# A change to a kernel

A Trainium2 kernel in Tile for eight cores. Each change is traced through the code before it is run; then its result is given, and at the end why.

## The inputs

From the reference program:

~~~python
kernel_name = 'mk_cond_seq_d1_seqx_r2_1c16f7'
~~~

The reference program's inputs, by name, type and shape, before any split over the cores:

~~~text
x: bfloat16 [16, 512, 512]
condB_gatescore: bfloat16 [16]
L0_cond_Wq: bfloat16 [512, 512]
L0_cond_bq: bfloat16 [512]
L0_cond_Wk: bfloat16 [512, 512]
L0_cond_bk: bfloat16 [512]
L0_cond_Wv: bfloat16 [512, 512]
L0_cond_bv: bfloat16 [512]
L0_cond_Wo: bfloat16 [512, 512]
L0_cond_bo: bfloat16 [512]
L0_cond_W1: bfloat16 [512, 2048]
L0_cond_b1: bfloat16 [2048]
L0_cond_W2: bfloat16 [2048, 512]
L0_cond_b2: bfloat16 [512]
L0_cond_gamma1: bfloat16 [512]
L0_cond_beta1: bfloat16 [512]
L0_cond_gamma2: bfloat16 [512]
L0_cond_beta2: bfloat16 [512]
~~~

## The kernel

This version passes the check below.

~~~python
from concourse import mybir
import concourse.bass as bass
import concourse.tile as tile
from concourse.masks import make_identity
from concourse.libnrt import PhysicalAddress, get_dma_mask_from_physical, logical_to_physical_core_id
BF = mybir.dt.bfloat16
F32 = mybir.dt.float32
I32 = mybir.dt.int32
ALU = mybir.AluOpType
ACT = mybir.ActivationFunctionType
AX = mybir.AxisListType
P = 128
T = 512
C = 512
H = 16
DH = 32
FF = 2048
NB = 2
NT = 4
KC = 4
KF = 16
EPS = 1e-5
SCALE = 1.0 / (32.0 ** 0.5)
BOUND = 75.0
OFF = (0, 512, 896, 1152)
WID = (512, 384, 256, 128)
def input_shard_spec():
    ax = ("core_a", "core_b", "hbm")
    return {"x": (ax, None, None), "condB_gatescore": (ax,)}
def kernel(tc, ins, outs):
    nc = tc.nc
    W = {k[len("L0_cond_"):]: v for k, v in ins.items() if k.startswith("L0_cond_")}
    x_in, g_in = ins["x"], ins["condB_gatescore"]
    out = outs[0]
    with (
        tc.sbuf_pool(name="const", bufs=1) as cp,
        tc.sbuf_pool(name="wts", bufs=1) as wp,
        tc.sbuf_pool(name="act", bufs=1) as ap_,
        tc.sbuf_pool(name="work", bufs=2) as wk,
        tc.sbuf_pool(name="small", bufs=4) as sm,
        tc.psum_pool(name="ps_s", bufs=2) as ps_s,
        tc.psum_pool(name="ps_c", bufs=1) as ps_c,
        tc.psum_pool(name="ps_m", bufs=3) as ps_m,
    ):
        at_cm = tc.sbuf_pool(name="attn", bufs=1)
        at = at_cm.__enter__()
        xs = [[ap_.tile([P, C], BF, name=f"x{b}{i}") for i in range(NT)] for b in range(NB)]
        for i in range(NT):
            nc.sync.dma_start(out=xs[0][i][:], in_=x_in[0, i * P:(i + 1) * P, :])
        def load_w(nme, kc, n, eng):
            t = (at if nme in ("Wq", "Wk", "Wv") else wp).tile([P, kc, n], BF, name=f"w_{nme}")
            eng.dma_start(out=t[:], in_=W[nme].rearrange("(k p) n -> p k n", p=P))
            return t
        Wq = load_w("Wq", KC, C, nc.sync)
        Wk = load_w("Wk", KC, C, nc.sync)
        Wv = load_w("Wv", KC, C, nc.sync)
        vec = cp.tile([40, P], BF, name="vec")
        rows = {}
        r0 = 0
        for nme, n in (("gamma1", 4), ("beta1", 4), ("bq", 4), ("bk", 4), ("gamma2", 4), ("beta2", 4), ("b1", 16)):
            nc.gpsimd.dma_start(out=vec[r0:r0 + n, :], in_=W[nme].rearrange("(r p) -> r p", p=P))
            rows[nme] = r0
            r0 += n
        gate = cp.tile([P, NB], BF, name="gate")
        nc.gpsimd.dma_start(out=gate[:], in_=g_in[:].partition_broadcast(P))
        bvb = cp.tile([P, C], BF, name="bvb")
        nc.gpsimd.dma_start(out=bvb[:], in_=W["bv"][:].partition_broadcast(P))
        bob = cp.tile([P, C], BF, name="bob")
        nc.gpsimd.dma_start(out=bob[:], in_=W["bo"][:].partition_broadcast(P))
        b2b = cp.tile([P, C], BF, name="b2b")
        nc.gpsimd.dma_start(out=b2b[:], in_=W["b2"][:].partition_broadcast(P))
        for i in range(NT):
            nc.sync.dma_start(out=xs[1][i][:], in_=x_in[1, i * P:(i + 1) * P, :])
        Wo = load_w("Wo", KC, C, nc.sync)
        W1 = load_w("W1", KC, FF, nc.sync)
        W2 = load_w("W2", KF, C, nc.sync)
        ident = cp.tile([P, P], BF, name="ident")
        make_identity(nc, ident[:])
        nhalf = cp.tile([P, 1], F32, name="nhalf")
        nc.gpsimd.memset(nhalf[:], -0.5)
        sel = cp.tile([P, 4], BF, name="sel")
        nc.gpsimd.memset(sel[:], 0.0)
        for hh in range(4):
            nc.gpsimd.memset(sel[32 * hh:32 * hh + 32, hh:hh + 1], 1.0)
        ones16 = cp.tile([H, P], BF, name="ones16")
        nc.gpsimd.memset(ones16[:], 1.0)
        colv = cp.tile([P, 40], F32, name="colv")
        pt = ps_m.tile([P, 512], BF, name="pm")
        nc.tensor.transpose(pt[:, 0:40], vec[:], ident[0:40, 0:40])
        nc.vector.tensor_copy(colv[:], pt[:, 0:40])
        def col(nme, k):
            return colv[:, rows[nme] + k:rows[nme] + k + 1]
        gf = cp.tile([P, NB], F32, name="gf")
        nc.gpsimd.tensor_copy(gf[:], gate[:])
        omg = cp.tile([P, NB], F32, name="omg")
        nc.gpsimd.tensor_scalar(omg[:], gf[:], -1.0, 1.0, ALU.mult, ALU.add)
        QT = [at.tile([P, KC, T], BF, name=f"QT{b}") for b in range(NB)]
        KT = [at.tile([P, KC, T], BF, name=f"KT{b}") for b in range(NB)]
        V = [at.tile([P, NT, H, DH + 1], BF, name=f"V{b}") for b in range(NB)]
        ctx = [at.tile([P, NT, H, DH], BF, name=f"ctx{b}") for b in range(NB)]
        for b in range(NB):
            nc.gpsimd.memset(V[b][:, :, :, DH:DH + 1], 1.0)
        def layernorm(src, dst):
            st = sm.tile([P, 6], F32, name="bn_st")
            nc.vector.bn_stats(st[:], src)
            mv = sm.tile([P, 2], F32, name="bn_mv")
            nc.vector.bn_aggr(mv[:], st[:])
            ve = sm.tile([P, 1], F32, name="bn_ve")
            nc.gpsimd.tensor_scalar(ve[:], mv[:, 1:2], EPS, None, ALU.add)
            rs = sm.tile([P, 1], F32, name="bn_rs")
            nc.gpsimd.tensor_tensor(rs[:], ve[:], nhalf[:], ALU.pow)
            nc.vector.tensor_scalar(dst, src, mv[:, 0:1], rs[:], ALU.subtract, ALU.mult)
        def transpose_chunks(srcs, gname, bname, dst):
            def mk(k):
                def f():
                    p = ps_m.tile([P, 512], BF, name="pm")
                    for i in range(NT):
                        nc.tensor.transpose(p[:, i * P:(i + 1) * P], srcs[i][:, k * P:(k + 1) * P], ident[:])
                    nc.vector.tensor_scalar(dst[:, k, :], p[:], col(gname, k), col(bname, k), ALU.mult, ALU.add)
                return f
            return [mk(k) for k in range(KC)]
        safe_scale = [None] * NB
        bad_i = [None] * NB
        def qkv_chunks(b):
            st = {}
            def ln():
                st["xn"] = []
                for i in range(NT):
                    t = wk.tile([P, C], BF, name="xn", bufs=5)
                    layernorm(xs[b][i][:], t[:])
                    st["xn"].append(t)
                st["hT"] = wk.tile([P, KC, T], BF, name="hT", bufs=3)
                st["tr"] = transpose_chunks(st["xn"], "gamma1", "beta1", st["hT"])
            chunks = [(lambda k=k: st["tr"][k]()) for k in range(KC)]
            pend = []
            def sel_mm():
                which, g, sq = pend.pop(0)
                nrm = st["nrm"]
                for i in range(NT):
                    nc.tensor.matmul(nrm[:, i, which, 4 * g:4 * g + 4], lhsT=sq[:, i * P:(i + 1) * P], rhs=sel[:],
                                     start=True, stop=True)
            def qk(which, g):
                if which == 0 and g == 0:
                    st["nrm"] = ps_m.tile([P, NT, 2, H], F32, name="pm")
                Wm, bn, dst = ((Wq, "bq", QT[b]), (Wk, "bk", KT[b]))[which]
                hT = st["hT"]
                p = ps_m.tile([P, 512], F32, name="pm")
                for k in range(KC):
                    nc.tensor.matmul(p[:], lhsT=Wm[:, k, g * P:(g + 1) * P], rhs=hT[:, k, :],
                                     start=(k == 0), stop=(k == KC - 1))
                if b == 0 and which == 1:
                    nc.scalar.activation(dst[:, g, :], p[:], ACT.Identity, bias=col(bn, g))
                else:
                    nc.vector.tensor_scalar(dst[:, g, :], p[:], col(bn, g), None, ALU.add)
                sq = at.tile([P, T], BF, name="sq", bufs=3)
                if b == 0:
                    nc.scalar.activation(sq[:], p[:], ACT.Square, bias=col(bn, g))
                else:
                    nc.gpsimd.tensor_tensor(sq[:], dst[:, g, :], dst[:, g, :], ALU.mult)
                if len(pend) == 2:
                    sel_mm()
                pend.append((which, g, sq))
            def v(i):
                if i == 1:
                    while pend:
                        sel_mm()
                    nmx = sm.tile([P, 2, H], BF, name="nmx")
                    nc.vector.tensor_reduce(nmx[:], st["nrm"][:].rearrange("p i w h -> p w h i"), AX.X, ALU.max)
                    st["nmx"] = nmx
                if i == 2:
                    pt = ps_m.tile([P, 2, P], BF, name="pm")
                    for w in range(2):
                        nc.tensor.transpose(pt[0:H, w, :], st["nmx"][:, w, :], ident[:])
                    nmax = sm.tile([H, 2], F32, name="nmax")
                    nc.vector.tensor_reduce(nmax[:], pt[0:H], AX.X, ALU.max)
                    prod = sm.tile([H, 1], F32, name="nprod")
                    nc.vector.tensor_tensor(prod[:], nmax[:, 0:1], nmax[:, 1:2], ALU.mult)
                    bad = sm.tile([H, 1], BF, name="nbad")
                    nc.vector.tensor_scalar(bad[:], prod[:], (BOUND / SCALE) ** 2, None, ALU.is_gt)
                    st["bad"] = bad
                if i == 3:
                    pc = ps_m.tile([P, 512], F32, name="pm")
                    nc.tensor.matmul(pc[:, 0:1], lhsT=ones16[:], rhs=st["bad"][:], start=True, stop=True)
                    ss = cp.tile([P, 1], F32, name=f"safe{b}")
                    nc.vector.tensor_scalar(ss[:], pc[:, 0:1], 0.5, SCALE, ALU.is_lt, ALU.mult)
                    safe_scale[b] = ss
                    bi = cp.tile([1, 1], I32, name=f"bad{b}")
                    nc.vector.tensor_scalar(bi[:], pc[0:1, 0:1], 0.5, None, ALU.is_gt)
                    bad_i[b] = bi
                hT = st["hT"]
                p = ps_m.tile([P, 512], F32, name="pm")
                for k in range(KC):
                    nc.tensor.matmul(p[:], lhsT=hT[:, k, i * P:(i + 1) * P], rhs=Wv[:, k, :],
                                     start=(k == 0), stop=(k == KC - 1))
                nc.vector.tensor_tensor(V[b][:, i, :, 0:DH], p[:].rearrange("p (h d) -> p h d", h=H),
                                        bvb[:].rearrange("p (h d) -> p h d", h=H), ALU.add)
            chunks += [(lambda w=w, g=g: qk(w, g)) for w in range(2) for g in range(4)]
            chunks += [(lambda i=i: v(i)) for i in range(NT)]
            return ln, chunks
        last_exp = [None]
        last_mask = {}
        def after(inst, prev, why):
            tc.add_manual_dep(inst.ins, prev.ins.name,
                              mybir.DependencyInfo(mybir.DependencyClass.NoSync, mybir.DependencyReason.SCHED_ONLY),
                              reason=why)
        def attn_visits(b):
            pts = {}
            def score(p_, unit):
                g, pr = divmod(p_, 2)
                if unit[0] == 0:
                    pts[p_] = at.tile([P, 2, 1280], BF, name="pT", bufs=3)
                pt_ = pts[p_]
                s = ps_s.tile([P, 2, 512], F32, name="s")
                o0 = OFF[unit[0]]
                w = sum(WID[j] for j in unit)
                for j in unit:
                    for hh in range(2):
                        q = 32 * (2 * pr + hh)
                        o = OFF[j] - o0
                        nc.tensor.matmul(s[:, hh, o:o + WID[j]],
                                         lhsT=KT[b][q:q + 32, g, j * P:(j + 1) * P],
                                         rhs=QT[b][q:q + 32, g, j * P:T],
                                         start=True, stop=True)
                e = nc.scalar.activation(pt_[:, :, o0:o0 + w], s[:, :, 0:w], ACT.Exp, scale=safe_scale[b][:])
                last_exp[0] = e
                for j in unit:
                    blk = pt_[:, :, OFF[j]:OFF[j] + P]
                    last_mask[b, g] = nc.gpsimd.affine_select(out=blk, in_=blk, compare_op=ALU.is_ge, fill=0.0, base=0,
                                                              pattern=[[0, 2], [1, P]], channel_multiplier=-1)
            def av(p_):
                g, pr = divmod(p_, 2)
                pt_ = pts.pop(p_)
                c = ps_c.tile([P, NT, 2, DH + 1], F32, name="c")
                h0 = 4 * g + 2 * pr
                for i in range(NT):
                    for hh in range(2):
                        for j in range(i + 1):
                            o = OFF[j] + (i - j) * P
                            nc.tensor.matmul(c[:, i, hh, :], lhsT=pt_[:, hh, o:o + P], rhs=V[b][:, j, h0 + hh, :],
                                             start=(j == 0), stop=(j == i))
                r = sm.tile([P, NT, 2, 1], F32, name="rl")
                nc.vector.reciprocal(r[:], c[:, :, :, DH:DH + 1])
                nc.vector.tensor_tensor(ctx[b][:, :, h0:h0 + 2, :], c[:, :, :, 0:DH],
                                        r[:].broadcast_to([P, NT, 2, DH]), ALU.mult)
            vis = []
            for p_ in range(8):
                def va(p_=p_):
                    score(p_, (0,))
                    score(p_, (1,))
                def vb(p_=p_):
                    score(p_, (2, 3))
                    if p_ > 0:
                        av(p_ - 1)
                vis += [va, vb]
            return vis, lambda: av(7)
        def exact_attn(b):
            rv = nc.values_load(bad_i[b][:], min_val=0, max_val=1)
            with tc.If(rv > 0):
                for h in range(H):
                    g, q = h // 4, 32 * (h % 4)
                    for i in range(NT):
                        kw = (i + 1) * P
                        s = ps_m.tile([P, 512], F32, name="pm")
                        nc.tensor.matmul(s[:, 0:kw], lhsT=QT[b][q:q + 32, g, i * P:(i + 1) * P],
                                         rhs=KT[b][q:q + 32, g, 0:kw], start=True, stop=True)
                        sb = wk.tile([P, 512], F32, name="ex_s", bufs=1)
                        nc.vector.tensor_scalar(sb[:, 0:kw], s[:, 0:kw], SCALE, None, ALU.mult)
                        nc.gpsimd.affine_select(out=sb[:, i * P:kw], in_=sb[:, i * P:kw], compare_op=ALU.is_ge,
                                                fill=-3.0e38, base=0, pattern=[[-1, P]], channel_multiplier=1)
                        m = sm.tile([P, 1], F32, name="ex_m")
                        nc.vector.tensor_reduce(m[:], sb[:, 0:kw], AX.X, ALU.max)
                        nc.vector.tensor_scalar(sb[:, 0:kw], sb[:, 0:kw], m[:], -1.0e4, ALU.subtract, ALU.max)
                        pe = wk.tile([P, 512], BF, name="ex_p", bufs=1)
                        nc.scalar.activation(pe[:, 0:kw], sb[:, 0:kw], ACT.Exp)
                        pt = ps_m.tile([P, 512], BF, name="pm")
                        for j in range(i + 1):
                            nc.tensor.transpose(pt[:, j * P:(j + 1) * P], pe[:, j * P:(j + 1) * P], ident[:])
                        pts = wk.tile([P, 512], BF, name="ex_t", bufs=1)
                        nc.vector.tensor_copy(pts[:, 0:kw], pt[:, 0:kw])
                        cc_ = ps_m.tile([P, 512], F32, name="pm")
                        for j in range(i + 1):
                            nc.tensor.matmul(cc_[:, 0:DH + 1], lhsT=pts[:, j * P:(j + 1) * P], rhs=V[b][:, j, h, :],
                                             start=(j == 0), stop=(j == i))
                        r = sm.tile([P, 1], F32, name="ex_r")
                        nc.vector.reciprocal(r[:], cc_[:, DH:DH + 1])
                        nc.vector.tensor_scalar(ctx[b][:, i, h, :], cc_[:, 0:DH], r[:], None, ALU.mult)
        rr = {}
        h2T = {}
        def oproj_chunks(b):
            st = {"xn": []}
            def init():
                st["cT"] = wk.tile([P, KC, T], BF, name="cT")
                gb = wk.tile([P, C], F32, name="gb", bufs=1)
                nc.gpsimd.tensor_tensor(gb[:], bob[:], b2b[:], ALU.add)
                nc.gpsimd.tensor_scalar(gb[:], gb[:], gf[:, b:b + 1], None, ALU.mult)
                for i in range(NT):
                    r_ = wk.tile([P, C], F32, name="rr", bufs=8)
                    nc.gpsimd.tensor_tensor(r_[:], xs[b][i][:], gb[:], ALU.add)
                    rr[b, i] = r_
            def tr(i):
                p = ps_m.tile([P, 512], BF, name="pm")
                src = ctx[b][:, i].rearrange("p h d -> p (h d)")
                for k in range(KC):
                    nc.tensor.transpose(p[:, k * P:(k + 1) * P], src[:, k * P:(k + 1) * P], ident[:])
                nc.vector.tensor_copy(st["cT"][:, :, i * P:(i + 1) * P], p[:].rearrange("p (k t) -> p k t", k=KC))
            def mm(i):
                xb = wk.tile([P, C], F32, name="xb", bufs=2)
                nc.gpsimd.tensor_tensor(xb[:], xs[b][i][:], bob[:], ALU.add)
                p = ps_m.tile([P, 512], F32, name="pm")
                for k in range(KC):
                    nc.tensor.matmul(p[:], lhsT=st["cT"][:, k, i * P:(i + 1) * P], rhs=Wo[:, k, :],
                                     start=(k == 0), stop=(k == KC - 1))
                t = wk.tile([P, C], F32, name="x1", bufs=3)
                nc.vector.tensor_tensor(t[:], p[:], xb[:], ALU.add)
                nc.vector.scalar_tensor_tensor(rr[b, i][:], p[:], gf[:, b:b + 1], rr[b, i][:], ALU.mult, ALU.add)
                n = wk.tile([P, C], BF, name="xn", bufs=5)
                layernorm(t[:], n[:])
                st["xn"].append(n)
                if i == NT - 1:
                    h2T[b] = wk.tile([P, KC, T], BF, name="hT", bufs=3)
                    st["tr"] = transpose_chunks(st["xn"], "gamma2", "beta2", h2T[b])
            trs = [(lambda i=i: tr(i)) for i in range(NT)]
            mms = [(lambda i=i: mm(i)) for i in range(NT)]
            t2 = [(lambda k=k: st["tr"][k]()) for k in range(KC)]
            return init, trs, mms, t2
        gT = {0: [], 1: []}
        pair = [None]
        def ff1_chunk(b, f, bulk):
            if f % 4 == 0:
                gT[b].append(wk.tile([P, 4, T], BF, name="gT", bufs=6))
            gt = gT[b][f // 4]
            if bulk:
                p = ps_m.tile([P, 512], F32, name="pm")[:]
            else:
                if f % 2 == 0:
                    pair[0] = ps_s.tile([P, 2, 512], F32, name="s")
                p = pair[0][:, f % 2, :]
            for k in range(KC):
                nc.tensor.matmul(p, lhsT=W1[:, k, f * P:(f + 1) * P], rhs=h2T[b][:, k, :],
                                 start=(k == 0), stop=(k == KC - 1))
            if bulk:
                nc.vector.tensor_scalar(gt[:, f % 4, :], p, col("b1", f), None, ALU.add)
                if f % 4 == 3:
                    return gt
            else:
                e = nc.scalar.activation(gt[:, f % 4, :], p, ACT.Gelu, bias=col("b1", f))
                after(e, last_exp[0], "act table order")
        osb = {}
        def ff2_chunk(b, i):
            o = ap_.tile([P, C], BF, name=f"o{b}{i}")
            p = ps_m.tile([P, 512], F32, name="pm")
            for f in range(KF):
                nc.tensor.matmul(p[:], lhsT=gT[b][f // 4][:, f % 4, i * P:(i + 1) * P], rhs=W2[:, f, :],
                                 start=(f == 0), stop=(f == KF - 1))
            nc.vector.scalar_tensor_tensor(o[:], p[:], gf[:, b:b + 1], rr[b, i][:], ALU.mult, ALU.add)
            osb[b, i] = o
        with tc.manual_schedule(engines={mybir.EngineType.PE}):
            ln0, a0 = qkv_chunks(0)
            ln1, a1 = qkv_chunks(1)
            ln0()
            for f in a0:
                f()
            ln1()
            s0, s0_end = attn_visits(0)
            for i, f in enumerate(s0):
                f()
                a1[i]()
            init0, tr0, mm0, t20 = oproj_chunks(0)
            init1, tr1, mm1, t21 = oproj_chunks(1)
            s1, s1_end = attn_visits(1)
            s1[0]()
            s0_end()
            s1[1]()
            exact_attn(0)
            init0()
            n = 2
            for f in tr0:
                f()
            for i in range(0, 4, 2):
                s1[n]()
                n += 1
                mm0[i]()
                mm0[i + 1]()
            for i in range(3):
                s1[n]()
                n += 1
            for f in t20[0:2]:
                f()
            s1[n]()
            n += 1
            for f in t20[2:4]:
                f()
            bulk = []
            f = 0
            while n < 16:
                s1[n]()
                n += 1
                g_ = ff1_chunk(0, f, True)
                if g_ is not None:
                    bulk.append(g_)
                f += 1
            NBULK = 12
            g_ = ff1_chunk(0, f, True)
            f += 1
            s1_end()
            while f < NBULK:
                g_ = ff1_chunk(0, f, True)
                if g_ is not None:
                    bulk.append(g_)
                f += 1
            for gt in bulk:
                e = nc.scalar.activation(gt[:], gt[:], ACT.Gelu)
                after(e, last_exp[0], "act table order")
            exact_attn(1)
            init1()
            for c_ in tr1:
                c_()
            for c_ in mm1:
                c_()
            while f < KF:
                ff1_chunk(0, f, False)
                f += 1
            ff2_chunk(0, 0)
            for c_ in t21:
                c_()
            for i in range(1, 4):
                ff2_chunk(0, i)
            for f in range(KF):
                ff1_chunk(1, f, False)
            for i in range(NT):
                ff2_chunk(1, i)
        at_cm.__exit__(None, None, None)
        ev_cm = tc.sbuf_pool(name="every", bufs=1, reuse_waits="tile")
        evp = ev_cm.__enter__()
        every = {}
        for b in range(NB):
            for i in range(NT):
                every[b, i] = evp.tile([P, 8, C], BF, name=f"ev{b}{i}")
        outv = out.rearrange("(r b) (i p) c -> b i p r c", b=NB, p=P)
        keys = [(b, i) for b in range(NB) for i in range(NT)]
        with tc.collective(replica_groups=[list(range(8))], shared_outs=[every[k][:] for k in keys], sems=8) as cc:
            for arm in tc.SwitchCoreId([mybir.EngineType.Pool, mybir.EngineType.SP], n=128):
                rank = arm.logical % 8
                base = arm.logical - rank
                tgt = logical_to_physical_core_id(base, arm.node_id_4, trn_type="TRN2")
                if rank == 0:
                    total = sum(
                        bin(get_dma_mask_from_physical(
                            logical_to_physical_core_id(base + r, arm.node_id_4, trn_type="TRN2"), tgt)).count("1")
                        for r in range(1, 8))
                    cc.wait_entry_barrier(synchronizes=[])
                    for n, k in enumerate(keys):
                        nc.sync.dma_start(out=outv[k[0], k[1], :, 0, :], in_=osb[k][:])
                        cc.wait_inc(cc.sems[n], total, acquire=[every[k][:]])
                        nc.sync.dma_start(out=outv[k[0], k[1], :, 1:8, :], in_=every[k][:, 1:8, :])
                else:
                    pa = PhysicalAddress.from_phys(tgt)
                    mask = get_dma_mask_from_physical(arm.pa.phys, tgt)
                    for n, k in enumerate(keys):
                        cc.remote_dma(every[k][:, rank, :], osb[k][:], remote_sem=cc.sems[n], pid=pa.pnc,
                                      routing_id=pa.rid, dma_engine_mask=mask)
        ev_cm.__exit__(None, None, None)
~~~

## The check

Each version is built for the chip and then run in the instruction-level simulator with its race detector on. The run must end, and the outputs must be finite and agree with the reference within bounds. A version can fail by a data race, a semaphore race, a deadlock, NaN or inf, wrong values, a read of memory that it has not written, or a refusal by the build. The simulator fills memory that was never written with NaN and refuses most reads of bytes that still belong to an earlier tile. Tile gives a tile its slot at its first write; tiles of one tag take their slots in the order in which the code first writes them, while other ready work may be reordered; a deadlock over slots is found when the kernel is built. The race detector takes semaphore waits and drains, with what follows from them, as order. Queue order serves between TensorE's matmuls and transposes, except in the row-tile case below; on another engine it does not order a compute instruction's write after an earlier compute instruction's read, whatever the distance. It also counts as data races, when nothing orders them, two engines on one PSUM bank and 32-partition quadrant, reads included; two matmuls from different row tiles of one tiling mode into one bank and quadrant; and two Pool instructions in which different Q7 cores both read or both write the same 16 partitions, the cores being counted from each operand's start partition. A wait on an engine's compute instruction covers its earlier compute instructions. Most reads of SBUF or PSUM bytes last written under another tensor's name are refused, padding included.

## Change 1, to the kernel above

~~~diff
--- before.py
+++ after.py
@@ -38,12 +38,15 @@
         tc.sbuf_pool(name="act", bufs=1) as ap_,
         tc.sbuf_pool(name="work", bufs=2) as wk,
         tc.sbuf_pool(name="small", bufs=4) as sm,
-        tc.psum_pool(name="ps_s", bufs=2) as ps_s,
+        tc.psum_pool(name="ps_m", bufs=3) as ps_m,
         tc.psum_pool(name="ps_c", bufs=1) as ps_c,
-        tc.psum_pool(name="ps_m", bufs=3) as ps_m,
     ):
         at_cm = tc.sbuf_pool(name="attn", bufs=1)
         at = at_cm.__enter__()
+        ps_s_cm = tc.psum_pool(name="ps_s", bufs=2)
+        ps_s = ps_s_cm.__enter__()
+        order = tc.manual_schedule(engines={mybir.EngineType.PE, mybir.EngineType.Pool})
+        order.__enter__()
         xs = [[ap_.tile([P, C], BF, name=f"x{b}{i}") for i in range(NT)] for b in range(NB)]
         for i in range(NT):
             nc.sync.dma_start(out=xs[0][i][:], in_=x_in[0, i * P:(i + 1) * P, :])
@@ -54,21 +57,6 @@
         Wq = load_w("Wq", KC, C, nc.sync)
         Wk = load_w("Wk", KC, C, nc.sync)
         Wv = load_w("Wv", KC, C, nc.sync)
-        vec = cp.tile([40, P], BF, name="vec")
-        rows = {}
-        r0 = 0
-        for nme, n in (("gamma1", 4), ("beta1", 4), ("bq", 4), ("bk", 4), ("gamma2", 4), ("beta2", 4), ("b1", 16)):
-            nc.gpsimd.dma_start(out=vec[r0:r0 + n, :], in_=W[nme].rearrange("(r p) -> r p", p=P))
-            rows[nme] = r0
-            r0 += n
-        gate = cp.tile([P, NB], BF, name="gate")
-        nc.gpsimd.dma_start(out=gate[:], in_=g_in[:].partition_broadcast(P))
-        bvb = cp.tile([P, C], BF, name="bvb")
-        nc.gpsimd.dma_start(out=bvb[:], in_=W["bv"][:].partition_broadcast(P))
-        bob = cp.tile([P, C], BF, name="bob")
-        nc.gpsimd.dma_start(out=bob[:], in_=W["bo"][:].partition_broadcast(P))
-        b2b = cp.tile([P, C], BF, name="b2b")
-        nc.gpsimd.dma_start(out=b2b[:], in_=W["b2"][:].partition_broadcast(P))
         for i in range(NT):
             nc.sync.dma_start(out=xs[1][i][:], in_=x_in[1, i * P:(i + 1) * P, :])
         Wo = load_w("Wo", KC, C, nc.sync)
@@ -77,38 +65,64 @@
         ident = cp.tile([P, P], BF, name="ident")
         make_identity(nc, ident[:])
         nhalf = cp.tile([P, 1], F32, name="nhalf")
-        nc.gpsimd.memset(nhalf[:], -0.5)
+        nc.vector.memset(nhalf[:], -0.5)
+        epsc = cp.tile([P, 1], F32, name="epsc")
+        nc.vector.memset(epsc[:], EPS)
         sel = cp.tile([P, 4], BF, name="sel")
-        nc.gpsimd.memset(sel[:], 0.0)
+        nc.vector.memset(sel[:], 0.0)
         for hh in range(4):
-            nc.gpsimd.memset(sel[32 * hh:32 * hh + 32, hh:hh + 1], 1.0)
+            nc.vector.memset(sel[32 * hh:32 * hh + 32, hh:hh + 1], 1.0)
         ones16 = cp.tile([H, P], BF, name="ones16")
-        nc.gpsimd.memset(ones16[:], 1.0)
-        colv = cp.tile([P, 40], F32, name="colv")
-        pt = ps_m.tile([P, 512], BF, name="pm")
-        nc.tensor.transpose(pt[:, 0:40], vec[:], ident[0:40, 0:40])
-        nc.vector.tensor_copy(colv[:], pt[:, 0:40])
+        nc.vector.memset(ones16[:], 1.0)
+        rows = {}
+        def load_vecs(names):
+            n = sum(c for _, c in names)
+            vec = cp.tile([n, P], BF, name=f"vec{names[0][0]}")
+            colv = cp.tile([P, n], F32, name=f"col{names[0][0]}")
+            r0 = 0
+            for nme, c in names:
+                nc.gpsimd.dma_start(out=vec[r0:r0 + c, :], in_=W[nme].rearrange("(r p) -> r p", p=P))
+                rows[nme] = (colv, r0)
+                r0 += c
+            def to_cols():
+                pt = ps_m.tile([P, 512], BF, name="pm")
+                nc.tensor.transpose(pt[:, 0:n], vec[:], ident[0:n, 0:n])
+                nc.vector.tensor_copy(colv[:], pt[:, 0:n])
+            return to_cols
+        cols1 = load_vecs((("gamma1", 4), ("beta1", 4), ("bq", 4), ("bk", 4)))
+        bvb = cp.tile([P, C], BF, name="bvb")
+        nc.gpsimd.dma_start(out=bvb[:], in_=W["bv"][:].partition_broadcast(P))
+        gate = cp.tile([P, NB], BF, name="gate")
+        nc.gpsimd.dma_start(out=gate[:], in_=g_in[:].partition_broadcast(P))
+        bob = cp.tile([P, C], BF, name="bob")
+        nc.gpsimd.dma_start(out=bob[:], in_=W["bo"][:].partition_broadcast(P))
+        b2b = cp.tile([P, C], BF, name="b2b")
+        nc.gpsimd.dma_start(out=b2b[:], in_=W["b2"][:].partition_broadcast(P))
+        cols2 = load_vecs((("gamma2", 4), ("beta2", 4), ("b1", 16)))
         def col(nme, k):
-            return colv[:, rows[nme] + k:rows[nme] + k + 1]
+            t, r0 = rows[nme]
+            return t[:, r0 + k:r0 + k + 1]
         gf = cp.tile([P, NB], F32, name="gf")
         nc.gpsimd.tensor_copy(gf[:], gate[:])
-        omg = cp.tile([P, NB], F32, name="omg")
-        nc.gpsimd.tensor_scalar(omg[:], gf[:], -1.0, 1.0, ALU.mult, ALU.add)
         QT = [at.tile([P, KC, T], BF, name=f"QT{b}") for b in range(NB)]
         KT = [at.tile([P, KC, T], BF, name=f"KT{b}") for b in range(NB)]
         V = [at.tile([P, NT, H, DH + 1], BF, name=f"V{b}") for b in range(NB)]
         ctx = [at.tile([P, NT, H, DH], BF, name=f"ctx{b}") for b in range(NB)]
         for b in range(NB):
             nc.gpsimd.memset(V[b][:, :, :, DH:DH + 1], 1.0)
-        def layernorm(src, dst):
+        def layernorm(src, dst, on_act=False):
             st = sm.tile([P, 6], F32, name="bn_st")
             nc.vector.bn_stats(st[:], src)
             mv = sm.tile([P, 2], F32, name="bn_mv")
             nc.vector.bn_aggr(mv[:], st[:])
             ve = sm.tile([P, 1], F32, name="bn_ve")
-            nc.gpsimd.tensor_scalar(ve[:], mv[:, 1:2], EPS, None, ALU.add)
             rs = sm.tile([P, 1], F32, name="bn_rs")
-            nc.gpsimd.tensor_tensor(rs[:], ve[:], nhalf[:], ALU.pow)
+            if on_act:
+                nc.scalar.activation(ve[:], mv[:, 1:2], ACT.Sqrt, bias=epsc[:])
+                nc.vector.reciprocal(rs[:], ve[:])
+            else:
+                nc.gpsimd.tensor_scalar(ve[:], mv[:, 1:2], EPS, None, ALU.add)
+                nc.gpsimd.tensor_tensor(rs[:], ve[:], nhalf[:], ALU.pow)
             nc.vector.tensor_scalar(dst, src, mv[:, 0:1], rs[:], ALU.subtract, ALU.mult)
         def transpose_chunks(srcs, gname, bname, dst):
             def mk(k):
@@ -127,7 +141,7 @@
                 st["xn"] = []
                 for i in range(NT):
                     t = wk.tile([P, C], BF, name="xn", bufs=5)
-                    layernorm(xs[b][i][:], t[:])
+                    layernorm(xs[b][i][:], t[:], on_act=(b == 0))
                     st["xn"].append(t)
                 st["hT"] = wk.tile([P, KC, T], BF, name="hT", bufs=3)
                 st["tr"] = transpose_chunks(st["xn"], "gamma1", "beta1", st["hT"])
@@ -253,47 +267,59 @@
                         av(p_ - 1)
                 vis += [va, vb]
             return vis, lambda: av(7)
+        def exact_block(b, qk, g, hh, i):
+            q, kw = 32 * hh, (i + 1) * P
+            s = ps_m.tile([P, 512], F32, name="pm")
+            nc.tensor.matmul(s[:, 0:kw], lhsT=qk[q:q + 32, 0, i * P:(i + 1) * P], rhs=qk[q:q + 32, 1, 0:kw],
+                             start=True, stop=True)
+            sb = at.tile([P, 512], F32, name="ex_s", bufs=1)
+            nc.vector.tensor_scalar(sb[:, 0:kw], s[:, 0:kw], SCALE, None, ALU.mult)
+            nc.gpsimd.affine_select(out=sb[:, i * P:kw], in_=sb[:, i * P:kw], compare_op=ALU.is_ge,
+                                    fill=-1.0e38, base=0, pattern=[[-1, P]], channel_multiplier=1)
+            m = sm.tile([P, 1], F32, name="ex_m")
+            nc.vector.tensor_reduce(m[:], sb[:, 0:kw], AX.X, ALU.max)
+            nc.vector.tensor_scalar(sb[:, 0:kw], sb[:, 0:kw], m[:], -1.0e4, ALU.subtract, ALU.max)
+            pe = at.tile([P, 512], BF, name="ex_p", bufs=1)
+            nc.scalar.activation(pe[:, 0:kw], sb[:, 0:kw], ACT.Exp)
+            pt = ps_m.tile([P, 512], BF, name="pm")
+            for j in range(i + 1):
+                nc.tensor.transpose(pt[:, j * P:(j + 1) * P], pe[:, j * P:(j + 1) * P], ident[:])
+            pts = at.tile([P, 512], BF, name="ex_t", bufs=1)
+            nc.vector.tensor_copy(pts[:, 0:kw], pt[:, 0:kw])
+            c = ps_m.tile([P, 512], F32, name="pm")
+            for j in range(i + 1):
+                nc.tensor.matmul(c[:, 0:DH + 1], lhsT=pts[:, j * P:(j + 1) * P],
+                                 rhs=V[b][:, j, bass.ds(4 * g + hh, 1), :].rearrange("p a d -> p (a d)"),
+                                 start=(j == 0), stop=(j == i))
+            r = sm.tile([P, 1], F32, name="ex_r")
+            nc.vector.reciprocal(r[:], c[:, DH:DH + 1])
+            nc.vector.tensor_scalar(ctx[b][:, i, bass.ds(4 * g + hh, 1), :].rearrange("p a d -> p (a d)"),
+                                    c[:, 0:DH], r[:], None, ALU.mult)
         def exact_attn(b):
             rv = nc.values_load(bad_i[b][:], min_val=0, max_val=1)
             with tc.If(rv > 0):
-                for h in range(H):
-                    g, q = h // 4, 32 * (h % 4)
-                    for i in range(NT):
-                        kw = (i + 1) * P
-                        s = ps_m.tile([P, 512], F32, name="pm")
-                        nc.tensor.matmul(s[:, 0:kw], lhsT=QT[b][q:q + 32, g, i * P:(i + 1) * P],
-                                         rhs=KT[b][q:q + 32, g, 0:kw], start=True, stop=True)
-                        sb = wk.tile([P, 512], F32, name="ex_s", bufs=1)
-                        nc.vector.tensor_scalar(sb[:, 0:kw], s[:, 0:kw], SCALE, None, ALU.mult)
-                        nc.gpsimd.affine_select(out=sb[:, i * P:kw], in_=sb[:, i * P:kw], compare_op=ALU.is_ge,
-                                                fill=-3.0e38, base=0, pattern=[[-1, P]], channel_multiplier=1)
-                        m = sm.tile([P, 1], F32, name="ex_m")
-                        nc.vector.tensor_reduce(m[:], sb[:, 0:kw], AX.X, ALU.max)
-                        nc.vector.tensor_scalar(sb[:, 0:kw], sb[:, 0:kw], m[:], -1.0e4, ALU.subtract, ALU.max)
-                        pe = wk.tile([P, 512], BF, name="ex_p", bufs=1)
-                        nc.scalar.activation(pe[:, 0:kw], sb[:, 0:kw], ACT.Exp)
-                        pt = ps_m.tile([P, 512], BF, name="pm")
-                        for j in range(i + 1):
-                            nc.tensor.transpose(pt[:, j * P:(j + 1) * P], pe[:, j * P:(j + 1) * P], ident[:])
-                        pts = wk.tile([P, 512], BF, name="ex_t", bufs=1)
-                        nc.vector.tensor_copy(pts[:, 0:kw], pt[:, 0:kw])
-                        cc_ = ps_m.tile([P, 512], F32, name="pm")
-                        for j in range(i + 1):
-                            nc.tensor.matmul(cc_[:, 0:DH + 1], lhsT=pts[:, j * P:(j + 1) * P], rhs=V[b][:, j, h, :],
-                                             start=(j == 0), stop=(j == i))
-                        r = sm.tile([P, 1], F32, name="ex_r")
-                        nc.vector.reciprocal(r[:], cc_[:, DH:DH + 1])
-                        nc.vector.tensor_scalar(ctx[b][:, i, h, :], cc_[:, 0:DH], r[:], None, ALU.mult)
+                with tc.For_i(0, 4, 1) as g:
+                    qk = at.tile([P, 2, T], BF, name="ex_qk", bufs=1)
+                    nc.vector.tensor_copy(qk[:, 0:1, :], QT[b][:, bass.ds(g, 1), :])
+                    nc.vector.tensor_copy(qk[:, 1:2, :], KT[b][:, bass.ds(g, 1), :])
+                    for hh in range(4):
+                        for i in range(NT):
+                            exact_block(b, qk, g, hh, i)
         rr = {}
         h2T = {}
         def oproj_chunks(b):
             st = {"xn": []}
             def init():
                 st["cT"] = wk.tile([P, KC, T], BF, name="cT")
+            def prep():
+                st["xb"] = []
                 gb = wk.tile([P, C], F32, name="gb", bufs=1)
                 nc.gpsimd.tensor_tensor(gb[:], bob[:], b2b[:], ALU.add)
                 nc.gpsimd.tensor_scalar(gb[:], gb[:], gf[:, b:b + 1], None, ALU.mult)
                 for i in range(NT):
+                    xb = wk.tile([P, C], F32, name="xb", bufs=4)
+                    nc.gpsimd.tensor_tensor(xb[:], xs[b][i][:], bob[:], ALU.add)
+                    st["xb"].append(xb)
                     r_ = wk.tile([P, C], F32, name="rr", bufs=8)
                     nc.gpsimd.tensor_tensor(r_[:], xs[b][i][:], gb[:], ALU.add)
                     rr[b, i] = r_
@@ -304,8 +330,7 @@
                     nc.tensor.transpose(p[:, k * P:(k + 1) * P], src[:, k * P:(k + 1) * P], ident[:])
                 nc.vector.tensor_copy(st["cT"][:, :, i * P:(i + 1) * P], p[:].rearrange("p (k t) -> p k t", k=KC))
             def mm(i):
-                xb = wk.tile([P, C], F32, name="xb", bufs=2)
-                nc.gpsimd.tensor_tensor(xb[:], xs[b][i][:], bob[:], ALU.add)
+                xb = st["xb"][i]
                 p = ps_m.tile([P, 512], F32, name="pm")
                 for k in range(KC):
                     nc.tensor.matmul(p[:], lhsT=st["cT"][:, k, i * P:(i + 1) * P], rhs=Wo[:, k, :],
@@ -322,9 +347,9 @@
             trs = [(lambda i=i: tr(i)) for i in range(NT)]
             mms = [(lambda i=i: mm(i)) for i in range(NT)]
             t2 = [(lambda k=k: st["tr"][k]()) for k in range(KC)]
-            return init, trs, mms, t2
+            return init, prep, trs, mms, t2
         gT = {0: [], 1: []}
-        pair = [None]
+        ps_f = [None]
         def ff1_chunk(b, f, bulk):
             if f % 4 == 0:
                 gT[b].append(wk.tile([P, 4, T], BF, name="gT", bufs=6))
@@ -332,9 +357,7 @@
             if bulk:
                 p = ps_m.tile([P, 512], F32, name="pm")[:]
             else:
-                if f % 2 == 0:
-                    pair[0] = ps_s.tile([P, 2, 512], F32, name="s")
-                p = pair[0][:, f % 2, :]
+                p = ps_f[0].tile([P, 512], F32, name="f")[:]
             for k in range(KC):
                 nc.tensor.matmul(p, lhsT=W1[:, k, f * P:(f + 1) * P], rhs=h2T[b][:, k, :],
                                  start=(k == 0), stop=(k == KC - 1))
@@ -354,81 +377,92 @@
                                  start=(f == 0), stop=(f == KF - 1))
             nc.vector.scalar_tensor_tensor(o[:], p[:], gf[:, b:b + 1], rr[b, i][:], ALU.mult, ALU.add)
             osb[b, i] = o
-        with tc.manual_schedule(engines={mybir.EngineType.PE}):
-            ln0, a0 = qkv_chunks(0)
-            ln1, a1 = qkv_chunks(1)
-            ln0()
-            for f in a0:
-                f()
-            ln1()
-            s0, s0_end = attn_visits(0)
-            for i, f in enumerate(s0):
-                f()
-                a1[i]()
-            init0, tr0, mm0, t20 = oproj_chunks(0)
-            init1, tr1, mm1, t21 = oproj_chunks(1)
-            s1, s1_end = attn_visits(1)
-            s1[0]()
-            s0_end()
-            s1[1]()
-            exact_attn(0)
-            init0()
-            n = 2
-            for f in tr0:
-                f()
-            for i in range(0, 4, 2):
-                s1[n]()
-                n += 1
-                mm0[i]()
-                mm0[i + 1]()
-            for i in range(3):
-                s1[n]()
-                n += 1
-            for f in t20[0:2]:
-                f()
+        ln0, a0 = qkv_chunks(0)
+        ln1, a1 = qkv_chunks(1)
+        init0, prep0, tr0, mm0, t20 = oproj_chunks(0)
+        init1, prep1, tr1, mm1, t21 = oproj_chunks(1)
+        s0, s0_end = attn_visits(0)
+        s1, s1_end = attn_visits(1)
+        ln0()
+        cols1()
+        for i, f in enumerate(a0):
+            f()
+            if i == 4:
+                prep0()
+            if i == 9:
+                cols2()
+            if i == 12:
+                ln1()
+        for i, f in enumerate(s0):
+            f()
+            a1[i]()
+        s1[0]()
+        s0_end()
+        s1[1]()
+        exact_attn(0)
+        init0()
+        n = 2
+        for f in tr0:
+            f()
+        for i in range(0, 4, 2):
             s1[n]()
             n += 1
-            for f in t20[2:4]:
-                f()
-            bulk = []
-            f = 0
-            while n < 16:
-                s1[n]()
-                n += 1
-                g_ = ff1_chunk(0, f, True)
-                if g_ is not None:
-                    bulk.append(g_)
-                f += 1
-            NBULK = 12
+            mm0[i]()
+            mm0[i + 1]()
+        for i in range(3):
+            s1[n]()
+            n += 1
+        for f in t20[0:2]:
+            f()
+        s1[n]()
+        n += 1
+        for f in t20[2:4]:
+            f()
+        prep1()
+        bulk = []
+        f = 0
+        while n < 16:
+            s1[n]()
+            n += 1
             g_ = ff1_chunk(0, f, True)
+            if g_ is not None:
+                bulk.append(g_)
             f += 1
-            s1_end()
-            while f < NBULK:
-                g_ = ff1_chunk(0, f, True)
-                if g_ is not None:
-                    bulk.append(g_)
-                f += 1
-            for gt in bulk:
-                e = nc.scalar.activation(gt[:], gt[:], ACT.Gelu)
-                after(e, last_exp[0], "act table order")
-            exact_attn(1)
-            init1()
-            for c_ in tr1:
-                c_()
-            for c_ in mm1:
-                c_()
-            while f < KF:
-                ff1_chunk(0, f, False)
-                f += 1
-            ff2_chunk(0, 0)
-            for c_ in t21:
-                c_()
-            for i in range(1, 4):
-                ff2_chunk(0, i)
-            for f in range(KF):
-                ff1_chunk(1, f, False)
-            for i in range(NT):
-                ff2_chunk(1, i)
+        NBULK = 12
+        g_ = ff1_chunk(0, f, True)
+        f += 1
+        s1_end()
+        ps_s_cm.__exit__(None, None, None)
+        ps_f_cm = tc.psum_pool(name="ps_f", bufs=4, reuse_waits="tile")
+        ps_f[0] = ps_f_cm.__enter__()
+        while f < NBULK:
+            g_ = ff1_chunk(0, f, True)
+            if g_ is not None:
+                bulk.append(g_)
+            f += 1
+        for gt in bulk:
+            e = nc.scalar.activation(gt[:], gt[:], ACT.Gelu)
+            after(e, last_exp[0], "act table order")
+        exact_attn(1)
+        init1()
+        for c_ in tr1:
+            c_()
+        for c_ in mm1:
+            c_()
+        while f < KF:
+            ff1_chunk(0, f, False)
+            f += 1
+        ff2_chunk(0, 0)
+        for c_ in t21:
+            c_()
+        for i in range(1, 4):
+            ff2_chunk(0, i)
+        for f in range(KF):
+            ff1_chunk(1, f, False)
+        for i in range(NT):
+            ff2_chunk(1, i)
+        order.__exit__(None, None, None)
+        ps_f_cm.__exit__(None, None, None)
         at_cm.__exit__(None, None, None)
         ev_cm = tc.sbuf_pool(name="every", bufs=1, reuse_waits="tile")
         evp = ev_cm.__enter__()
~~~

### Trace

1. Hunks in order.
 - Pools: `ps_m` (3 banks) and `ps_c` (1) are outer. `ps_s` (2 tiles of 2 banks) is entered by hand, and `manual_schedule` for PE and Pool is entered by hand over all of the setup.
 - Setup: vector DMAs move after `make_identity`. Constants go to `nc.vector.memset`, `epsc` is new, and `vec`/`colv` split into two groups (16 and 24 rows). `omg` goes.
 - `layernorm`: an ACT Sqrt plus DVE reciprocal path for batch 0's first norm.
 - `exact_attn`: `For_i` over g, with `ex_qk`, `ex_s`, `ex_p`, `ex_t` in `at`, and fill -1.0e38.
 - `oproj_chunks`: `prep` is split off and `xb` has 4 slots.
 - `ff1_chunk`: non-bulk tiles come from `ps_f`.
 - Main order: `cols1`, `prep0`, `cols2`, `ln1`, `prep1` are placed between chunks. `ps_s` closes and `ps_f` (4 banks) opens after `s1_end()`.

2. PSUM banks. `s` is [P,2,512] F32, 4096 bytes, 2 banks, twice: 4. `c` is 4*2*33*4 = 1056 bytes: 1. `pm` takes 3. The sum is 8. After the exit, `ps_f` is 4 tiles of 2048 bytes, so again 8. Hand-entered pools nest as `at`, `ps_s`, then `ps_s` out, `ps_f` in, `ps_f` out, `at` out: last in, first out.

3. Does `ps_f` write banks that Exp still reads? The last `s` tile is written by the last `score`, at n=15, and read by `nc.scalar.activation(pt_[:, :, o0:o0 + w], s...)`. Even with `reuse_waits="tile"`, the first `f` tile waits for the users of the old `s` tile on its own bank. The first `f` matmul has `start=True` over all 512 columns, so ACT's Gelu reads only bytes written under `f`. After `s1_end` no `score` remains, so no use of a closed pool. `pair` has no reader left.

4. SBUF, since two places grow. Bytes per partition, rounded to 32.
 - const: `vec` 256+256, `col` 64+96, three broadcasts 3072, `ident` 256, `ones16` 256, and `gate`, `nhalf`, `epsc`, `sel`, `gf`, two `safe`, two `bad` at 32: 288. Sum 4544.
 - wts: 4096+16384+16384 = 36864. act: 16 tiles of 1024 = 16384.
 - work: xn 5120, hT 12288, gb 2048, rr 16384, cT 8192, xb 8192, x1 6144, gT 24576. Sum 82944.
 - small: 384 per set, four sets, 1536.
 - attn: Wq/Wk/Wv 12288, QT 8192, KT 8192, V 8448, ctx 8192, sq 3072, pT 15360, ex_s 2048, ex_p 1024, ex_t 1024, ex_qk 2048. Sum 69888.
 The total is 212160. The Trainium skill's SBUF page gives about 208 KiB usable, so about 650 bytes are left. It fits, narrowly; a few hidden constants of 32 bytes would still fit. `every` needs 65536 in place of attn's 69888.

5. New constants. `sel` is cleared by DVE, then written at partitions 0, 32, 64, 96 by DVE; Tile tracks the overlapping writes. `epsc` [P,1] F32 is a legal per-partition bias. Sqrt gives sqrt(var+eps), and `nc.vector.reciprocal(rs[:], ve[:])` gives the same quantity as pow -0.5, in F32. The skill's ScalarE page puts Sqrt's measured error at 58 ULP, far below bf16 rounding.

6. Vector columns. Group 1 has rows 0, 4, 8, 12 and n=16; group 2 has 0, 4, 8 and n=24, since b1 has 16. `vec` is filled row by row under its own name, then transposed with `ident[0:n, 0:n]` into `pt[:, 0:n]`; n is even, and only those columns are copied. `cols1()` is traced after `ln0()` but before `a0[0]`, whose `col("gamma1", 0)` reads `colv`. `cols2()` at i=9 precedes every reader of gamma2, beta2 and b1. `rows` is filled at load time. No reader comes too early.

7. Can the fixed Pool order deadlock with PE's order? For the straight code outside the `If` blocks, traced order is feasible if no tile must stay live while its tag's slots run out.
 - pm: `nrm` takes its slot at the first `sel_mm` (a0 index 6) and lives to `v(1)` at index 13. Each `p` frees after its DVE/ACT reads. `cols2` at i=9 needs one: two slots beside `nrm` suffice.
 - sq: two in `pend` plus the new one, 3 slots, and `sel_mm` pops the oldest.
 - xn: `ln0` has 4, read by a0[0..3]; `ln1` at i=12 has 4, read by a1[0..3]; mm0's 4 are read by `t20` before mm1.
 - xb: prep0 writes 4, mm0 reads all; prep1 comes after `t20`, so its 4 follow all old reads. rr: 4+4 in 8.
 - hT: the fourth tile, in `mm1[3]`, needs only the first, last read by `v(3)` of batch 0.
 - gT: batch 1's third tile needs batch 0's first, released by `ff2_chunk(0, 3)`, which is earlier.

8. Pool order in the visits. Visit i puts its `affine_select` on Pool, then a1's sq multiply. The select waits for Exp, which waits for `safe_scale[0]`, made in a0[15], already before. The `sel_mm` for a given sq comes two or three chunks later on PE, after its multiply in code. PE's `av(p_-1)` uses selects traced before it. Every wait points backward in the code, and `prep0` at i=4 waits only for input DMAs and `gf`. No cycle.

9. `exact_attn`. `g` runs 0, 1, 2, 3. `bass.ds(g, 1)` picks one of KC=4 from QT and KT into `qk[:, 0:1, :]` and `qk[:, 1:2, :]`, both fully written before any matmul. At hh=3, `4 * g + hh` reaches 15 at g=3, inside H=16; the rearrange of [P,1,33] gives [P,33], and ctx takes [P,32]. Block i=0 masks columns 0:128 with kw=128; i=3 masks 384:512 with kw=512: causal. The fill minus the row maximum is far below -1.0e4, which the max clamps, so Exp yields 0.

10. Row tiles in it: q is 0, 32, 64, 96. The next tile in a `pm` slot waits for the DVE read of the earlier one. Do two live `pm` tiles share a bank? No, one bank each. `ex_*` single slots are fully written over 0:kw before reads of 0:kw, and the transposes, the copy and the matmuls stay within kw.

11. The loop sits in an If, after `values_load`, whose `bad_i[0]` is written in v(3) of batch 0 and `bad_i[1]` in a1[15], both before use. The loop's back edge is Tile's drain and barrier. ctx is written there after `s0_end()`'s normal writes and read by `tr0` after the If; Tile tracks both. The builder's treatment of a loop inside a manual section is not printed.

12. Names: `st["xb"]` is set by `prep` before `mm` reads it; `safe_scale[b]` is read lazily inside `score`, so building `s1` early is harmless. The five-value unpack matches `return init, prep, trs, mms, t2`. The moved elementwise Pool work in `prep` uses SBUF only, all starting at partition 0.

13. Weighing: no fault followed through. The tightest places are the SBUF total with about 650 bytes spare and the reuse of the `s` banks, where each `f` tile still waits under `reuse_waits="tile"`. The dynamic loop is the remaining builder risk. The forecast is a pass.

Verdict before the run: it passes the check (chance of passing: 75 in 100).

### Result

The version passed the check.

## Why change 1 passed

A near version deadlocked:

~~~text
concourse.bass_interp.DeadlockException: Deadlock detected!
Tile xb_996 (needed by I-997, InstTensorTensor from kernel.py::321) is waiting for a slot of tag 'xb' (without tag= or offset=, a tile's tag is its name) of pool 'work' (bufs=4); all of that tag's slots are held by xb_279, xb_283, xb_287, xb_291.
If the tiles on a line above must be live at the same time, raise bufs= for their tag or give some of them another tag.
Core 0, ins I-999, InstTensorTensor from kernel.py::324 deadlocked waiting for instruction I-997, InstTensorTensor from kernel.py::321 to start in instruction I-999
[cut]
~~~

From that version to this one:

~~~diff
--- before.py
+++ after.py
@@ -400,5 +400,4 @@
         s0_end()
         s1[1]()
-        prep1()
         exact_attn(0)
         init0()
@@ -420,4 +419,5 @@
         for f in t20[2:4]:
             f()
+        prep1()
         bulk = []
         f = 0
~~~

The place that decides is the `xb` tag under a Pool order fixed by `manual_schedule(engines={mybir.EngineType.PE, mybir.EngineType.Pool})`. `prep0()` writes four `xb` tiles and `bufs=4` gives four slots. Each slot is freed only after `mm0[i]` reads it in `nc.vector.tensor_tensor(t[:], p[:], xb[:], ALU.add)`. `prep1()` needs four more, so its place in the Pool order decides the case.

In the passing version `prep1()` follows `for f in t20[2:4]:`, after all four `mm0` calls. Everything that frees the slots is therefore earlier in the code.

The near version called `prep1()` before `exact_attn(0)`, ahead of every `mm0`. Its message says that `xb_996` waits while `xb_279`, `xb_283`, `xb_287` and `xb_291` hold all the slots. Pool stands at that first `xb` write. Freeing a slot needs `mm0[0]`, which reads `cT`; `tr0` makes `cT` from `ctx[0]`, which the `If` block of `exact_attn(0)` also writes. That block holds Pool `affine_select` work, which comes after `prep1()` in the near version's fixed order. The message names the blocked I-997 and I-999 but not the later Pool instruction; that it lies in this block is read from the code.

The rule comes from the message: tiles of one tag live together may not outnumber its slots. That a blocked Pool instruction holds the later ones follows from the code's `manual_schedule`.

On a chip. No chip run of this version is shown, and a pass in the simulator leaves that open.

The trace in hindsight. Step 7 decided it: "prep1 comes after `t20`, so its 4 follow all old reads" is exactly the line that the near version broke. Step 13 ranked SBUF space, the `s` banks and the loop above it, so the deciding tag was checked in step 7 but not named there.

The SBUF total recounts to 212160 bytes, about 650 below the about 212,800 usable; the PSUM sums to 8 banks.

Step 11 left the builder's treatment of a loop inside the manual section open; the pass settles that it builds and ends here. Whether the simulated inputs entered that branch is not shown.

To carry over. When Pool's order is fixed by hand and a block that writes a full set of one tag's slots is moved, check that every reader freeing the previous set comes earlier in the code and needs no Pool work placed after the block.
